# A change to a kernel

A Trainium2 kernel in raw Bass. Each change is traced through the code before it is run; then its result is given, and at the end why.

## The inputs

From the reference program:

~~~python
kernel_name = 'mk_seq_postln_d1_jaxref_r8_72d564'
_drawn_inputs = setup_inputs
def setup_inputs(seed: int=0):
    np.random.seed(seed)
    _w = jnp.asarray
    def _L0_attn_setup():
        import jax, jax.numpy as jnp
        import numpy as np
        EMBED_DIM = 256
        NUM_HEADS = 16
        HEAD_DIM = EMBED_DIM // NUM_HEADS
        BASE = 10000.0
        def rotate_half(x):
            half = x.shape[-1] // 2
            x1, x2 = (x[..., :half], x[..., half:])
            return jnp.concatenate([-x2, x1], axis=-1)
        def apply_rope(x, base=BASE):
            S, Dh = (x.shape[-2], x.shape[-1])
            inv_freq = 1.0 / base ** (jnp.arange(0, Dh, 2, dtype=jnp.float32) / Dh)
            t = jnp.arange(S, dtype=jnp.float32)
            freqs = jnp.einsum('i,j->ij', t, inv_freq)
            emb = jnp.concatenate([freqs, freqs], axis=-1)
            return x * jnp.cos(emb) + rotate_half(x) * jnp.sin(emb)
        key = jax.random.key(seed)
        ks = jax.random.split(key, 9)
        B, S, D = (2, 256, EMBED_DIM)
        xavier = lambda k, shape: jax.random.uniform(k, shape, jnp.float32, -1.0, 1.0) * float(np.sqrt(6.0 / (shape[0] + shape[1])))
        return {'x': jax.random.normal(ks[0], (B, S, D), jnp.float32), 'q_w': xavier(ks[1], (D, D)), 'k_w': xavier(ks[2], (D, D)), 'v_w': xavier(ks[3], (D, D)), 'q_b': jnp.zeros((D,), jnp.float32), 'k_b': jnp.zeros((D,), jnp.float32), 'v_b': jnp.zeros((D,), jnp.float32), 'out_w': xavier(ks[4], (D, D)), 'out_b': jnp.zeros((D,), jnp.float32)}
    _L0_attn_in = _L0_attn_setup()
    def _L0_ffn_setup():
        import jax, jax.numpy as jnp
        import numpy as np
        B, S, H, E, I, TOPK = (1, 128, 256, 16, 128, 2)
        SCALE = 1.0
        key = jax.random.key(seed)
        k0, k1, k2, k3 = jax.random.split(key, 4)
        hidden_states = jax.random.normal(k0, (B, S, H), dtype=jnp.float32)
        gate_w = jax.random.normal(k1, (E, H), dtype=jnp.float32) * 0.02
        gate_up_proj = jax.random.normal(k2, (E, H, 2 * I), dtype=jnp.float32) / np.sqrt(H)
        down_proj = jax.random.normal(k3, (E, I, H), dtype=jnp.float32) / np.sqrt(I)
        return {'hidden_states': hidden_states, 'gate_w': gate_w, 'gate_up_proj': gate_up_proj, 'down_proj': down_proj}
    _L0_ffn_in = _L0_ffn_setup()
    _d = {'L0_attn_x': _L0_attn_in['x'], 'L0_attn_q_w': _L0_attn_in['q_w'], 'L0_attn_k_w': _L0_attn_in['k_w'], 'L0_attn_v_w': _L0_attn_in['v_w'], 'L0_attn_q_b': _L0_attn_in['q_b'], 'L0_attn_k_b': _L0_attn_in['k_b'], 'L0_attn_v_b': _L0_attn_in['v_b'], 'L0_attn_out_w': _L0_attn_in['out_w'], 'L0_attn_out_b': _L0_attn_in['out_b'], 'L0_ffn_gate_w': _L0_ffn_in['gate_w'], 'L0_ffn_gate_up_proj': _L0_ffn_in['gate_up_proj'], 'L0_ffn_down_proj': _L0_ffn_in['down_proj']}
    _x0 = _d['L0_attn_x']
    _d['L0_attn_x'] = jax.random.normal(jax.random.fold_in(jax.random.key(seed), 1), (16, 256, 256), dtype=_x0.dtype)
    del _x0
    return _d
def setup_inputs(seed=0):
    import zlib
    import numpy as np
    out = dict(_drawn_inputs(seed))
    spreads = {'L0_attn_q_b': (0.0, 0.1),
     'L0_attn_k_b': (0.0, 0.1),
     'L0_attn_v_b': (0.0, 0.1),
     'L0_attn_out_b': (0.0, 0.1)}
    factors = {}
    for name, (base, spread) in spreads.items():
        noise = np.random.default_rng([zlib.crc32(name.encode()), seed]).standard_normal(out[name].shape)
        drawn = base * np.exp(spread * noise) if base else spread * noise
        out[name] = jnp.asarray(drawn.astype(out[name].dtype))
    for name, factor in factors.items():
        out[name] = (out[name] * factor).astype(out[name].dtype)
    return out
~~~

## The kernel

This version passes the check below. Parts that the changes do not touch are left out, as marked.

~~~python
from contextlib import ExitStack
import concourse.bass as bass
import numpy as np
from concourse import mybir
ALU = mybir.AluOpType
ACT = mybir.ActivationFunctionType
AX = mybir.AxisListType
F32 = mybir.dt.float32
BF16 = mybir.dt.bfloat16
F16 = mybir.dt.float16
I32 = mybir.dt.int32
U32 = mybir.dt.uint32
P = 128
B, S, D = 16, 256, 256
H, DH = 16, 16
E, I, TOPK = 16, 128, 2
TOK = B * S
TILES = TOK // P
KC = D // P
ST = S // P
EPS = 1e-5
# ... lines 22 to 24 left out
CAP = TOK + P
DEAD = NBLK - TOK * TOPK // P
SLOTS = E * CAP + DEAD * P
ROW = D + 2
GT = 4
GROUPS = TILES // GT
WARM_UP = 8
QROWS = 6 * DH
# ... lines 33 to 39 stand in the diff
NCONST = _at
UNITS = [
# ... lines 42 to 49 stand in the diff
]
NAMES = [u[1] for u in UNITS]
LAG = {u[1]: u[2] for u in UNITS}
BANK = {name: n % 2 for n, name in enumerate(NAMES)}
MAXLAG = 6
ITERATIONS = B + MAXLAG
ROUTE_STEPS = 6
def runs(i, lag):
    return 0 <= i - lag < B
def build(nc, x, xT, wqkT, wvT, woT, gateT, bqk, bv, bo, gup, down, const, pads, out):
# ... lines 60 to 62 left out
    xs_dram = nc.dram_tensor("xs_dram", (SLOTS, ROW), F32).ap()
    ys_dram = nc.dram_tensor("ys_dram", (TOK * TOPK + (E + DEAD) * P, D), F32).ap()
    ys_t = ys_dram[0:TOK * TOPK].rearrange("(t p k) d -> p t (k d)", p=P, k=TOPK)
    with ExitStack() as ctx:
        def sb(name, shape, dt=F32):
            return ctx.enter_context(nc.sbuf_tensor(name, shape, dt))
        def sem(name):
            return ctx.enter_context(nc.semaphore(name))
        cst = sb("cst", [P, NCONST])
# ... lines 72 to 78 stand in the diff
        wqk = sb("wqk", [P, KC, 2 * D])
# ... lines 80 to 97 stand in the diff
        max_twice = sb("max_twice", [P, ST, 2, 16])
        max_hi = sb("max_hi", [16, 2, S], BF16)
        mT = sb("mT", [16, 2, S], BF16)
        probs = sb("probs", [P, 4, 4, S])
        outT = sb("outT", [P, 2, 4, S])
# ... lines 103 to 107 left out
        moments = sb("moments", [P, ST, 2])
        vareps = sb("vareps", [P, ST])
        rstd = sb("rstd", [P, ST])
        shift = sb("shift", [P, ST])
        x1 = sb("x1", [P, TILES, ROW])
# ... lines 113 to 121 left out
        slot_i = sb("slot_i", [P, TILES, TOPK], I32)
# ... lines 123 to 125 left out
        wgu = sb("wgu", [P, KC, E, 2 * I])
        late = stacks[:].rearrange("p a b c h t -> p (a b c h t)").bitcast(F32)
        wgu_flat = wgu[:].rearrange("p c e f -> p c (e f)")
        wdn_flat = late[:, 0:E * D]
        wdn = wdn_flat.rearrange("p (e h) -> p e h", e=E)
        answers = [flat.rearrange("p (g a n) -> p g a n", g=GROUPS // 2, a=GT)
# ... lines 132 to 138 stand in the diff
        xgT = V_f[:, 0:2 * D].rearrange("p (u c t) -> p u c t", u=2, c=KC)
        sg = V_f[:, 2 * D:2 * D + 2 * I].rearrange("p (u i) -> p u i", u=2)
        inter = V_f[:, 2 * D + 2 * I:2 * D + 4 * I].rearrange("p (u i) -> p u i", u=2)
        interT = V_f[:, 2 * D + 4 * I:2 * D + 6 * I].rearrange("p (u t) -> p u t", u=2)
# ... lines 143 to 158 left out
        ps_score = ctx.enter_context(nc.psum_tensor("ps_score", [P, 2, 4, S], F32))
        ps_max = ctx.enter_context(nc.psum_tensor("ps_max", [P, 2, ST, S], F32))
        ps_unit = ctx.enter_context(nc.psum_tensor("ps_unit", [P, 2, 512], F32))
        s_const, s_wqk, s_w, s_experts = (sem("const_loaded"), sem("qk_weights_loaded"), sem("weights_loaded"),
                                          sem("experts_loaded"))
        s_setup, s_setup_pool = sem("setup_vector"), sem("setup_pool")
        s_xqk = [sem(f"xT_qk_loaded{u}") for u in range(2)]
        s_xv = [sem(f"xT_v_loaded{u}") for u in range(2)]
        s_xn = [sem(f"xn_loaded{u}") for u in range(2)]
        s_stack = [sem(f"stack_half_loaded{u}") for u in range(2)]
        s_mrows = [sem(f"max_rows_loaded{g}") for g in range(2)]
        filled = {n: sem(f"filled_{n}") for n in NAMES}
        emptied = {n: sem(f"emptied_{n}") for n in NAMES}
        s_score, s_exp = sem("score_pair_filled"), sem("exp_pair_done")
# ... lines 173 to 179 stand in the diff
        s_first = sem("first_expert_noted")
        s_route, s_chosen, s_running = sem("route_step"), sem("experts_chosen"), sem("running_sums")
        s_slot, s_scat = sem("slots_known"), sem("rows_placed")
        s_count, s_table, s_turned = sem("counts_filled"), sem("block_table_step"), sem("block_table_turned")
        s_of, s_answer = sem("experts_spread"), sem("answer_rows_known")
        s_pad, s_padded, s_be = sem("pad_rows_known"), sem("pad_rows_written"), sem("block_table_ready")
        s_weight = sem("top_weights_step")
        s_xg = [sem(f"rows_loaded{u}") for u in range(8)]
        s_xt, s_xte = sem("block_xT_filled"), sem("block_xT_emptied")
        s_gu, s_sg, s_in = sem("gate_up_filled"), sem("gate_silu_done"), sem("inter_done")
        s_it, s_ite = sem("interT_filled"), sem("interT_emptied")
        s_y, s_ye = sem("block_y_filled"), sem("block_y_emptied")
        s_ys = [sem(f"block_y_written{u}") for u in range(4)]
        s_yt = [sem(f"answers_loaded{g}") for g in range(GROUPS)]
        s_warm = sem("silu_table_loaded")
        s_zi, s_zn = sem("z_var_inverted"), sem("z_newton_step")
        s_z, s_zs, s_zm, s_zv, s_zr, s_o = (sem("z_step"), sem("z_stats"), sem("z_moments"), sem("z_var_eps"),
                                            sem("z_rstd"), sem("out_done"))
        s_out = [sem(f"out_written{u}") for u in range(2)]
        def unit(name, dt=F32):
            bank = ps_unit[:, BANK[name], :]
            return bank if dt == F32 else bank.bitcast(dt)
        def wait_bank(pe, i, name):
            n = NAMES.index(name)
            for back in range(1, len(UNITS) * (MAXLAG + 2)):
                m = n - back
                turn = i + (m // len(UNITS))
# ... lines 207 to 213 stand in the diff
        def was_emptied(engine, i, name):
# ... lines 215 to 252 stand in the diff
        def _(sp):
            sp.dma_start(xT_qk[:, 0], xT_c[:, :, 0:S]).then_inc(s_xqk[0], 16)
            sp.dma_start(wqk[:], wqkT.rearrange("(c p) n -> p c n", p=P)).then_inc(s_wqk, 16)
            sp.dma_start(bqk_sb[:], bqk).then_inc(s_wqk, 16)
            sp.dma_start(cst[:], const).then_inc(s_const, 16)
            for dst, src in ((wv[:], wvT.rearrange("(c p) n -> p c n", p=P)),
# ... lines 259 to 271 stand in the diff
                    if i >= 1:
                        sp.wait_ge(filled["qk1"], i)
                    sp.dma_start(xT_qk[:, 1 - u], xT_c[:, :, (i + 1) * S:(i + 2) * S]).then_inc(s_xqk[1 - u], 16)
                if runs(i, 1):
                    if i >= 3:
                        sp.wait_ge(filled["vv"], i - 2)
                    sp.dma_start(xT_v[:, 1 - u], xT_c[:, :, (i - 1) * S:i * S]).then_inc(s_xv[1 - u], 16)
                if runs(i, 3):
                    if i >= 5:
                        sp.wait_ge(s_xb, i - 4)
                    sp.dma_start(xn[:, 1 - u], x_t[:, (i - 3) * ST:(i - 2) * ST, :]).then_inc(s_xn[1 - u], 16)
                if i == 2:
                    sp.dma_start(xs_dram[E * CAP:, :], pads[E * P:, :]).then_inc(s_padded, 16)
                for n, at in enumerate(WGU_AT):
                    if at == i:
                        chunk, e = n // 2, (n % 2) * (E // 2)
                        sp.dma_start(wgu[:, chunk, e:e + E // 2],
# ... lines 289 to 303 stand in the diff
            sp.wait_ge(s_pad, 1)
            for e in range(0, E, 2):
                at = sp.value_load(pad_i[0:1, e:e + 1], min_val=0, max_val=E * CAP)
                sp.dma_start(xs_dram[bass.ds(at, P), :], pads[e * P:(e + 1) * P, :]).then_inc(s_padded, 16)
            def load(b, u8, first):
                at = sp.value_load(tab_i[0:1, 1, bass.ds(b, 1)], min_val=0, max_val=SLOTS - P)
# ... lines 310 to 312 left out
                sp.dma_start(xg[:, u8, :], xs_dram[bass.ds(at, P), :]).then_inc(s_xg[u8], 16)
            sp.wait_ge(s_be, 1)
            sp.wait_ge(s_padded, 16 * (E + 1))
            sp.wait_ge(s_scat, 16 * TOPK * TILES)
# ... lines 317 to 336 left out
        def _(pool):
            pool.memset(half_neg[:], -0.5).then_inc(s_setup_pool, 1)
            pool.memset(V[:], 0.0).then_inc(s_setup_pool, 1)
            pool.wait_ge(s_setup_pool, 2)
# ... lines 341 to 347 stand in the diff
                for t in range(ST):
                    n = ST * b + t
# ... lines 350 to 392 stand in the diff
                apart(pool)
                pool.indirect_dma_start(out=ys_dram,
                                        out_offset=bass.IndirectOffsetOnAxis(ap=answer_i[:, u4:u4 + 1], axis=0),
                                        in_=yb[:, u4, :], in_offset=None).then_inc(s_ys[u4], 16)
# ... lines 397 to 400 left out
        def _(act):
            def empty(i, name, dst, src):
                is_filled(act, i, name)
                nc.scalar.copy(dst, src).then_inc(emptied[name], 1)
            def exp(b, pair):
                slot = pair % 4
                act.wait_ge(s_score, 8 * b + pair + 1)
                if pair >= 4:
                    act.wait_ge(filled[f"pv{(pair - 4) // 2}"], b + 1)
# ... lines 410 to 415 stand in the diff
                    nc.scalar.activation(x1[:, ST * b + t, 0:D], y[:, t, :], ACT.Identity, scale=rstd[:, t:t + 1],
                                         bias=shift[:, t:t + 1]).then_inc(s_x1, 1)
            def maxima_twice(b, g):
                act.wait_ge(s_red, 16 * b + 8 * g + 8)
                nc.scalar.copy(max_twice[:, :, g].rearrange("p t (l h) -> p t l h", l=2),
                               negmax[:, :, g].unsqueeze(2).to_broadcast([P, ST, 2, 8])).then_inc(s_twice, 1)
            def first_expert(b):
                act.wait_ge(s_route, ROUTE_STEPS * b + 5)
                nc.scalar.copy(x1[:, ST * b:ST * b + ST, D + 1], best_i[:, :, 0]).then_inc(s_first, 1)
            for i in range(ITERATIONS):
                u = i % 2
                for step in range(8):
# ... lines 428 to 434 left out
                    for s, name, ulag in UNITS:
                        if s != step or not runs(i, ulag):
                            continue
                        if name[:2] == "pv":
                            g = int(name[2])
                            if i >= 5:
                                act.wait_ge(filled["tr1"], i - 4)
                            empty(i, name, outT[:, 1 - u, g, :], unit(name)[:, 0:S])
                        elif name[:2] == "mt":
                            g = int(name[2])
                            is_filled(act, i, name)
                            nc.scalar.copy(max_hi[:, g, :], unit(name)[0:16, 0:S]).then_inc(s_mhi, 1)
                            was_emptied(act, i, name)
                            act.dma_start(stacks[QROWS:SROWS, (u + ulag) % 2, 0, g],
                                          mT[:, g, :]).then_inc(s_mrows[g], 16)
                        elif name == "vv":
# ... lines 451 to 462 stand in the diff
                            empty(i, name, x1T[:], unit(name).rearrange("p (c t) -> p c t", c=KC))
                        elif name == "lg":
                            b = i - ulag
                            is_filled(act, i, name)
                            if b >= 1:
# ... lines 468 to 474 stand in the diff
            nc.scalar.activation(sg[:, 0, 0:1], half_neg[:, 0:1], ACT.Silu).then_inc(s_warm, 1)
            act.wait_ge(s_warm, 1)
            act.wait_ge(s_pad, 1)
            for e in range(1, E, 2):
                at = act.value_load(pad_i[0:1, e:e + 1], min_val=0, max_val=E * CAP)
                act.dma_start(xs_dram[bass.ds(at, P), :], pads[e * P:(e + 1) * P, :]).then_inc(s_padded, 16)
            def xT_out(b, u):
# ... lines 482 to 484 left out
                nc.scalar.copy(xgT[:, u].rearrange("p c t -> p (c t)"), ps_score[:, 0, 2 * u, :]).then_inc(s_xte, 1)
# ... lines 486 to 507 left out
        def _(dve):
            V_ = nc.vector
            V_.memset(ones16[:], 1.0).then_inc(s_setup, 1)
            pair = float(np.array([0x3F803F80], np.uint32).view(np.float32)[0])
# ... lines 512 to 518 stand in the diff
            dve.wait_ge(s_setup_pool, 4)
            def reduce_head(b, h):
                dve.wait_ge(s_max, 16 * b + h + 1)
                if b >= 1 and h % 8 == 0:
                    dve.wait_ge(s_twice, 2 * (b - 1) + h // 8 + 1)
                V_.tensor_reduce(negmax[:, :, h // 8, h % 8], ps_max[:, h % 2], X, ALU.max, negate=True).then_inc(s_red, 1)
            def unit_out(i, u, name):
# ... lines 526 to 535 stand in the diff
                    if b >= 1:
                        dve.wait_ge(s_mrows[g], 16 * b)
                    V_.scalar_tensor_tensor(out=mT[:, g, :], in0=max_hi[:, g, :], scalar=c("lower")[0:16, :],
                                            in1=unit(name)[0:16, 0:S], op0=ALU.mult, op1=ALU.add).then_inc(emptied[name], 1)
                elif name[:2] == "tr":
                    t = int(name[2])
                    sums = unit(name).rearrange("p (h j) -> p h j", j=32)
                    V_.reciprocal(inv[:, t, :], sums[:, :, DH:DH + 1].rearrange("p h j -> p (h j)")).then_inc(s_inv, 1)
                    dve.wait_ge(s_inv, ST * b + t + 1)
                    V_.tensor_tensor(attn[:, t].rearrange("p (h d) -> p h d", h=H), sums[:, :, 0:DH],
                                     inv[:, t, :].unsqueeze(2).to_broadcast([P, H, DH]), ALU.mult).then_inc(emptied[name], 1)
                elif name == "op":
                    dve.wait_ge(s_xb, b + 1)
                    if b >= 1:
                        dve.wait_ge(s_x1, ST * b)
                    V_.tensor_tensor(y[:], unit(name).rearrange("p (t d) -> p t d", t=ST), xb[:],
                                     ALU.add).then_inc(emptied[name], 1)
# ... lines 553 to 564 left out
            def route(b, n):
                at = ROUTE_STEPS * b
# ... lines 567 to 581 left out
                    V_.tensor_tensor(picked[:], c("expert").unsqueeze(1).unsqueeze(1).to_broadcast([P, ST, TOPK, E]),
                                     best_i[:, :, 0:TOPK].unsqueeze(3).to_broadcast([P, ST, TOPK, E]),
                                     ALU.is_equal).then_inc(s_route, 1)
                elif n == 7:
                    dve.wait_ge(s_route, at + 6)
                    if b >= 2:
                        dve.wait_ge(filled["ps"], b - 1)
                        dve.wait_ge(s_running, ST * (b - 1) + 1)
                    V_.tensor_tensor(chosen16[:, b % 2], picked[:, :, 0], picked[:, :, 1], ALU.add).then_inc(s_chosen, 1)
            for i in range(ITERATIONS):
                u = i % 2
                if i == 1:
                    dve.wait_ge(s_bias, 1)
                    V_.tensor_tensor(bo_sb[:], ps_max[:, 0, 0, :], bo_sb[:], ALU.add).then_inc(s_bo, 1)
                for step in range(8):
                    units = [name for s, name, lag in UNITS if s == step and runs(i, lag)]
                    for n in range(max(2, len(units))):
                        if n < 2 and runs(i, 2):
                            reduce_head(i - 2, 2 * step + n)
                        if n < 2 and runs(i, 5):
# ... lines 602 to 609 stand in the diff
                ins.then_inc(s_table, 1)
                dve.wait_ge(s_table, table_steps[0])
            dve.wait_ge(s_count, 1)
            V_.tensor_copy(pad_i[:], ps_max[0:1, 0, 0, 0:E]).then_inc(s_pad, 1)
            done(V_.tensor_tensor(blocks_i[:, 0], ps_max[:, 0, 0, 0:E], c("base"), ALU.subtract))
# ... lines 615 to 627 left out
            done(V_.tensor_scalar(turn16[:], c("ident"), tab_f[:, 4:5], None, ALU.mult))
# ... lines 629 to 704 left out
            def final(g):
                u = g % 2
                dve.wait_ge(s_zr, g + 1)
                root, var, half = z_rs[:, u], z_var[:, u], z_inv[:, u]
# ... lines 709 to 725 left out
        def _(pe):
            T = nc.tensor
            ident = c("ident")
            def scores(b, pair, par):
# ... lines 730 to 733 left out
                for n in range(2):
                    head = 2 * pair + n
                    for kt in range(ST):
                        mm = T.matmul(ps_score[:, pair % 2, 2 * n + kt, :],
                                      stacks[0:SROWS, par, 1, head // 8, head % 8, kt * P:(kt + 1) * P],
                                      stacks[0:SROWS, par, 0, head // 8, head % 8, :], start=True, stop=True)
                mm.then_inc(s_score, 1)
            def max_scores(b, head, par):
                if head % 8 == 0:
                    pe.wait_ge(s_stack[head // 8], 16 * STACK_DMAS * (b + 1))
                if 16 * b + head >= 2:
                    pe.wait_ge(s_red, 16 * b + head - 1)
                for qt in range(ST):
                    mm = T.matmul(ps_max[:, head % 2, qt, :],
                                  stacks[0:QROWS, par, 0, head // 8, head % 8, qt * P:(qt + 1) * P],
                                  stacks[0:QROWS, par, 1, head // 8, head % 8, :], start=True, stop=True)
                mm.then_inc(s_max, 1)
            def fill(i, name):
                b = i - LAG[name]
# ... lines 753 to 777 stand in the diff
                    for qt in range(ST):
                        mm = T.transpose(unit(name)[0:16, qt * P:(qt + 1) * P],
                                         max_twice[:, qt, g], ident)
                elif name[:2] == "pv":
                    g = int(name[2])
                    pe.wait_ge(s_exp, 8 * b + 2 * g + 2)
                    was_emptied(pe, b + LAG["vv"], "vv")
                    for kt in range(ST):
                        for n in range(4):
                            pair = 2 * g + n // 2
                            mm = T.matmul(unit(name)[32 * n:32 * n + 32, 0:S], V[:, par, kt, 4 * g + n, :],
                                          probs[:, pair % 4, 2 * (n % 2) + kt, :], start=(kt == 0), stop=(kt == ST - 1))
                elif name[:2] == "tr":
                    t = int(name[2])
                    was_emptied(pe, b + LAG["pv3"], "pv3")
                    for g in range(4):
                        mm = T.transpose(unit(name)[:, g * P:(g + 1) * P], outT[:, par, g, t * P:(t + 1) * P], ident)
                elif name in ("at", "xt"):
# ... lines 796 to 799 left out
                    for k in range(KC):
                        for t in range(ST):
                            rows = attn[:, t] if name == "at" else x1[:, ST * b + t, 0:D]
                            mm = T.transpose(unit(name)[:, k * S + t * P:k * S + (t + 1) * P],
                                             rows[:, k * P:(k + 1) * P], ident)
                elif name in ("op", "lg"):
                    before, lhs, wt, n = ("at", attnT, wo, D) if name == "op" else ("xt", x1T, gw, E)
                    was_emptied(pe, b + LAG[before], before)
                    for t in range(ST):
                        for k in range(KC):
                            mm = T.matmul(unit(name)[:, t * n:(t + 1) * n], lhs[:, k, t * P:(t + 1) * P], wt[:, k, :],
                                          start=(k == 0), stop=(k == KC - 1))
                elif name == "ps":
                    pe.wait_ge(s_chosen, b + 1)
                    pe.wait_ge(s_running, ST * b + ST)
                    place = unit(name)[:, 0:ST * E]
                    T.matmul(place, before16[:], chosen16[:, par].rearrange("p t e -> p (t e)"), start=True, stop=False)
                    mm = T.matmul(place, ones16[:], running16[:, ST * b:ST * b + ST].rearrange("p t e -> p (t e)"),
                                  start=False, stop=True)
                mm.then_inc(filled[name], 1)
            pe.wait_ge(s_wqk, 32)
            for i in range(ITERATIONS):
# ... lines 822 to 828 stand in the diff
                    mm.then_inc(s_bias, 1)
                if i == 2:
                    pe.wait_ge(s_bo, 1)
                for step in range(8):
                    units = [name for s, name, lag in UNITS if s == step and runs(i, lag)]
                    lag, pair = (3, step + 2) if step < 6 else (2, step - 6)
                    if runs(i, lag):
# ... lines 836 to 842 left out
            T.matmul(ps_max[:, 0, 0, 0:E], ones16[:], running16[:, TILES], start=True, stop=True).then_inc(s_count, 1)
            pe.wait_ge(s_table, 13)
            for n in range(2):
                mm = T.transpose(ps_score[0:1, 1, n, 0:P], tab_f[:, n:n + 1], ident)
# ... lines 847 to 856 left out
            def expert(b):
                return pe.value_load(tab_i[0:1, 0, bass.ds(b, 1)], min_val=0, max_val=(E - 1) * D)
            def blk(k, place):
# ... lines 860 to 863 left out
                if full or k < NBLK:
# ... lines 865 to 868 left out
                    for n in range(KC):
                        mm = T.transpose(ps_score[:, 0, 2 * u, n * P:(n + 1) * P], xg[:, u8, n * P:(n + 1) * P], ident)
                    mm.then_inc(s_xt, 1)
                if full or 0 <= k - 1 < NBLK:
# ... lines 873 to 876 left out
                    for n in range(KC):
                        mm = T.matmul(ps_score[:, 1, 2 * u, :], xgT[:, u, n, :],
# ... lines 879 to 904 left out
def constants():
    a = np.zeros((P, NCONST), np.float32)
    def put(name, v):
        lo, hi = CONST[name]
        a[:, lo:hi] = np.asarray(v, np.float32).reshape(-1, hi - lo)
    p = np.arange(P)
    put("ident", np.eye(P))
    put("before", p[:, None] < p[None, :])
    inv_freq = (np.float32(1.0) / np.float32(10000.0) ** (np.arange(0, DH, 2, dtype=np.float32) / np.float32(DH)))
    angle = (np.arange(S, dtype=np.float32)[:, None] * inv_freq.astype(np.float32)).astype(np.float32)
    cos, sin = np.cos(angle), np.sin(angle)
# ... lines 916 to 923 stand in the diff
    put("first", e * (CAP // P))
    put("base", e * CAP - (P - 1))
    put("answer", TOPK * (P * np.arange(TILES)[None, :] + p[:, None]))
    put("lower", np.where((p >= 8) & (p < 16), -1, 0))
    put("place", np.stack([p, P * p], 1))
# ... lines 929 to 934 left out
def kernel(L0_attn_x, L0_attn_q_w, L0_attn_k_w, L0_attn_v_w, L0_attn_q_b, L0_attn_k_b, L0_attn_v_b,
# ... lines 936 to 938 left out
    def arr(v):
        return np.ascontiguousarray(v)
    def by_dim(w):
        w = np.asarray(w)
        return w.reshape(2, 8, DH, -1).transpose(0, 2, 1, 3).reshape(w.shape)
    x = np.asarray(L0_attn_x).reshape(TOK, D)
    bqk = np.concatenate([by_dim(L0_attn_q_b), by_dim(L0_attn_k_b)])
    arrays = {
        "x": arr(x),
        "xT": arr(x.T),
        "wqkT": arr(np.concatenate([by_dim(L0_attn_q_w), by_dim(L0_attn_k_w)]).T),
# ... lines 950 to 956 stand in the diff
        "down": arr(L0_ffn_down_proj),
        "const": constants(),
        "pads": pad_rows(),
# ... lines 960 to 967 left out
~~~

## The check

Each version is built for the chip and then run in the instruction-level simulator with its race detector on. The run must end, and the outputs must be finite and agree with the reference within bounds. A version can fail by a data race, a semaphore race, a deadlock, NaN or inf, wrong values, a read of memory that it has not written, or a refusal by the build. The simulator fills memory that was never written with NaN and refuses most reads of bytes that still belong to an earlier tile.

## Change 1, to the kernel above

~~~diff
--- before.py
+++ after.py
@@ -33,7 +33,7 @@
 SROWS = QROWS + 2
 CONST = {}
 _at = 0
-for _name, _n in (("ident", P), ("before", P), ("cos", ST * P), ("sin", ST * P), ("expert", E),
+for _name, _n in (("ident", P), ("before", P), ("cos", S), ("sin", S), ("expert", E),
                   ("upto", E * E), ("first", E), ("base", E), ("place", 2), ("lower", 1), ("answer", TILES)):
     CONST[_name] = (_at, _at + _n)
     _at += _n
@@ -42,8 +42,8 @@
     (0, "qk0", 0), (0, "lg", 5), (0, "mt1", 3),
     (1, "tr0", 4), (1, "tr1", 4), (1, "pv0", 3),
     (2, "at", 4), (2, "pv1", 3), (2, "ps", 6),
-    (3, "tp0", 1), (3, "op", 4),
-    (4, "tp1", 1), (4, "qk1", 0), (4, "tp2", 1), (4, "mt0", 2),
+    (3, "op", 4),
+    (4, "qk1", 0), (4, "mt0", 2),
     (5, "pv2", 3),
     (6, "vv", 2),
     (7, "pv3", 3), (7, "xt", 4),
@@ -72,7 +72,6 @@
         def c(name):
             a, b = CONST[name]
             return cst[:, a:b]
-        ident16 = sb("ident16", [P, P], BF16)
         before16 = sb("before16", [P, P], F16)
         ones16 = sb("ones16", [P, P], F16)
         half_neg = sb("half_neg", [P, GT])
@@ -80,18 +79,16 @@
         wv = sb("wv", [P, KC, D])
         wo = sb("wo", [P, KC, D])
         gw = sb("gw", [P, KC, E])
-        bqk_sb = sb("bqk_sb", [P, 2 * D])
+        bqk_sb = sb("bqk_sb", [P, 4])
         bv_cols = sb("bv_cols", [P, KC, P])
         bo_sb = sb("bo_sb", [P, D])
         xT_qk = sb("xT_qk", [P, 2, KC, S])
         xT_v = sb("xT_v", [P, 2, KC, S])
         xn = sb("xn", [P, 2, ST, D])
         xb = sb("xb", [P, ST, D])
-        qk = sb("qk", [P, ST, 2 * D])
-        rope_a = sb("rope_a", [P, 2 * D])
-        rope_b = sb("rope_b", [P, 2 * D])
-        planes = sb("planes", [P, 2, ST, 3, 2 * D], BF16)
-        planesT = sb("planesT", [P, 4, 3, S], BF16)
+        rope_a = sb("rope_a", [P, 4, S])
+        rope_b = sb("rope_b", [P, 4, S])
+        planes = sb("planes", [P, 2, 4, 3, S], BF16)
         stacks = sb("stacks", [P, 2, 2, 2, 8, S], BF16)
         V = sb("V", [P, 2, ST, H, 32])
         negmax = sb("negmax", [P, ST, 2, 8])
@@ -132,7 +129,7 @@
                    for flat in (wgu[:].rearrange("p c e f -> p (c e f)"), late)]
         probs_f = probs[:].rearrange("p a b s -> p (a b s)")
         o = probs_f[:, 0:2 * GT * D].rearrange("p (u a h) -> p u a h", u=2, a=GT)
-        planes_f = planes[:].rearrange("p u t l n -> p (u t l n)").bitcast(F32)
+        planes_f = planes[:].rearrange("p u c l t -> p (u c l t)").bitcast(F32)
         z = planes_f[:, 0:2 * GT * D].rearrange("p (u a h) -> p u a h", u=2, a=GT)
         yb = planes_f[:, 2 * GT * D:2 * GT * D + 4 * D].rearrange("p (a h) -> p a h", a=4)
         V_f = V[:].rearrange("p u t h j -> p (u t h j)")
@@ -173,7 +170,10 @@
         s_max, s_red = sem("max_head_filled"), sem("max_head_reduced")
         s_twice, s_mhi = sem("max_twice_copied"), sem("max_high_part")
         s_bias, s_bo = sem("v_bias_projected"), sem("out_bias_ready")
-        s_rope = sem("rope_step")
+        s_cos = [sem(f"cos_product{j}") for j in range(2)]
+        s_swap = [sem(f"halves_swapped{j}") for j in range(2)]
+        s_rope = [sem(f"rope_step{j}") for j in range(2)]
+        s_high = [sem(f"rope_high_plane{j}") for j in range(2)]
         s_xb, s_inv = sem("x_with_bias"), sem("sums_inverted")
         s_stats, s_mom, s_ve, s_rstd, s_shift, s_x1 = (sem("ln_stats"), sem("ln_moments"), sem("ln_var_eps"),
                                                       sem("ln_rstd"), sem("ln_shift"), sem("x1_done"))
@@ -207,7 +207,11 @@
                 other = NAMES[m % len(UNITS)]
                 if BANK[other] == BANK[name] and runs(turn, LAG[other]):
                     if turn >= 0:
-                        pe.wait_ge(emptied[other], turn - LAG[other] + 1)
+                        b = turn - LAG[other]
+                        if other[:2] == "qk":
+                            pe.wait_ge(s_swap[int(other[2])], 4 * b + 4)
+                        else:
+                            pe.wait_ge(emptied[other], b + 1)
                     return
         def is_filled(engine, i, name):
             engine.wait_ge(filled[name], i - LAG[name] + 1)
@@ -215,38 +219,11 @@
             engine.wait_ge(emptied[name], i - LAG[name] + 1)
         def apart(engine):
             engine.nop(nofuse=True)
-        def rope(engine, ops, i, u, t):
-            n = 16 * i + 8 * t
-            cos = c("cos")[:, t * P:(t + 1) * P].unsqueeze(1).to_broadcast([P, 4, P])
-            sin = c("sin")[:, t * P:(t + 1) * P]
-            q4 = qk[:, t].rearrange("p (c n) -> p c n", c=4)
-            a4 = rope_a[:].rearrange("p (c n) -> p c n", c=4)
-            b4 = rope_b[:].rearrange("p (c n) -> p c n", c=4)
-            h = P // 2
-            if n > 0:
-                engine.wait_ge(s_rope, n)
-            engine.wait_ge(emptied[f"qk{t}"], i + 1)
-            ops.tensor_tensor(a4, q4, cos, ALU.mult).then_inc(s_rope, 1)
-            for lo, other in ((0, h), (h, 0)):
-                ops.tensor_tensor(b4[:, :, lo:lo + h], q4[:, :, other:other + h],
-                                  sin[:, lo:lo + h].unsqueeze(1).to_broadcast([P, 4, h]),
-                                  ALU.mult).then_inc(s_rope, 1)
-            engine.wait_ge(s_rope, n + 3)
-            ops.tensor_tensor(rope_a[:], rope_a[:], rope_b[:], ALU.add).then_inc(s_rope, 1)
-            if i >= 2:
-                engine.wait_ge(filled["tp2"], i - 1)
-            engine.wait_ge(s_rope, n + 4)
-            ops.tensor_scalar(planes[:, u, t, 0], rope_a[:], 1.0, 0.0, ALU.mult, ALU.add).then_inc(s_rope, 1)
-            engine.wait_ge(s_rope, n + 5)
-            ops.tensor_tensor(rope_b[:], rope_a[:], planes[:, u, t, 0], ALU.subtract).then_inc(s_rope, 1)
-            engine.wait_ge(s_rope, n + 6)
-            ops.tensor_scalar(planes[:, u, t, 1], rope_b[:], 1.0, 0.0, ALU.mult, ALU.add).then_inc(s_rope, 1)
-            engine.wait_ge(s_rope, n + 7)
-            ops.tensor_tensor(planes[:, u, t, 2], rope_b[:], planes[:, u, t, 1], ALU.subtract).then_inc(s_rope, 1)
         N_W_DMA = 5
         STACK_DMAS = 12
         WGU_AT = (0, 0, 4, 5)
         STACK_AT = (0, 3 * DH, 5 * DH)
+        ROPE = 5
         X = AX.X
         block = ctx.enter_context(nc.Block())
         @block.sync
@@ -259,13 +236,13 @@
                              (wo[:], woT.rearrange("(c p) n -> p c n", p=P)),
                              (gw[:], gateT.rearrange("(c p) n -> p c n", p=P)), (bv_cols[:], bv.rearrange("(c p) n -> p c n", p=P)), (bo_sb[:], bo)):
                 sp.dma_start(dst, src).then_inc(s_w, 16)
-            def stack_plane(b, u, hh, l):
-                for j in range(3 - l):
-                    at = STACK_AT[j] + l * DH
-                    sp.dma_start(stacks[at:at + DH, u, 0, hh], planesT[:, hh, l, :]).then_inc(s_stack[hh], 16)
+            def stack_plane(b, u, j, hh, l):
+                sp.wait_ge(s_high[j], b + 1)
+                if l:
+                    sp.wait_ge(s_rope[j], ROPE * b + 3 + l)
                 for n in range(3 - l):
-                    at = STACK_AT[l] + n * DH
-                    sp.dma_start(stacks[at:at + DH, u, 1, hh], planesT[:, 2 + hh, l, :]).then_inc(s_stack[hh], 16)
+                    at = STACK_AT[l] + n * DH if j else STACK_AT[n] + l * DH
+                    sp.dma_start(stacks[at:at + DH, u, j, hh], planes[:, u, 2 * j + hh, l, :]).then_inc(s_stack[hh], 16)
             for i in range(ITERATIONS):
                 u = i % 2
                 if runs(i + 1, 0):
@@ -289,15 +266,12 @@
                                      gup[e:e + E // 2, chunk * P:(chunk + 1) * P, :].rearrange("e p f -> p e f")
                                      ).then_inc(s_experts, 16)
                 if runs(i, 1):
-                    for l in range(3):
-                        was_emptied(sp, i, f"tp{l}")
-                        if l == 0 and runs(i, 3):
-                            sp.wait_ge(s_score, 8 * (i - 3) + 4)
-                        stack_plane(i - 1, 1 - u, 0, l)
-                    if runs(i, 3):
-                        sp.wait_ge(s_score, 8 * (i - 3) + 8)
-                    for l in range(3):
-                        stack_plane(i - 1, 1 - u, 1, l)
+                    for hh in range(2):
+                        if runs(i, 3):
+                            sp.wait_ge(s_score, 8 * (i - 3) + 4 * hh + 4)
+                        for j in range(2):
+                            for l in range(3):
+                                stack_plane(i - 1, 1 - u, j, hh, l)
                 if i == B + 2:
                     sp.wait_ge(s_score, 8 * B)
                     sp.dma_start(wdn, down.rearrange("e p h -> p e h")).then_inc(s_experts, 16)
@@ -341,7 +315,6 @@
             pool.memset(V[:, :, :, :, DH:DH + 1], 1.0).then_inc(s_setup_pool, 1)
             pool.wait_ge(s_const, 16)
             pool.tensor_copy(x1[:, :, D], c("answer")).then_inc(s_setup_pool, 1)
-            pool.wait_ge(s_w, 16 * N_W_DMA)
             pool.tensor_copy(running16[:, 0], c("first")).then_inc(s_running, 1)
             def running_sums(b):
                 pool.wait_ge(s_chosen, b + 1)
@@ -350,43 +323,70 @@
                     pool.wait_ge(s_running, n + 1)
                     pool.tensor_tensor(running16[:, n + 1], running16[:, n], chosen16[:, b % 2, t],
                                        ALU.add).then_inc(s_running, 1)
-            def place_rows(b):
+            def place_rows(b, t):
                 pool.wait_ge(s_slot, b + 1)
                 pool.wait_ge(s_first, b + 1)
-                for t in range(ST * b, ST * b + ST):
-                    for k in range(TOPK):
-                        pool.indirect_dma_start(out=xs_dram,
-                                                out_offset=bass.IndirectOffsetOnAxis(ap=slot_i[:, t, k:k + 1], axis=0),
-                                                in_=x1[:, t, :], in_offset=None).then_inc(s_scat, 16)
+                for k in range(TOPK):
+                    pool.indirect_dma_start(out=xs_dram,
+                                            out_offset=bass.IndirectOffsetOnAxis(ap=slot_i[:, ST * b + t, k:k + 1], axis=0),
+                                            in_=x1[:, ST * b + t, :], in_offset=None).then_inc(s_scat, 16)
+            def turn(b, j):
+                two = slice(2 * j, 2 * j + 2)
+                sin = c("sin").unsqueeze(1).to_broadcast([P, 2, S])
+                pool.wait_ge(s_swap[j], 4 * b + 4)
+                pool.tensor_tensor(rope_b[:, two], rope_b[:, two], sin, ALU.mult).then_inc(s_rope[j], 1)
+                pool.wait_ge(s_cos[j], 2 * b + 2)
+                pool.wait_ge(s_rope[j], ROPE * b + 1)
+                pool.tensor_tensor(rope_a[:, two], rope_a[:, two], rope_b[:, two], ALU.add).then_inc(s_rope[j], 1)
+            def split(b, u, j):
+                two = slice(2 * j, 2 * j + 2)
+                pool.wait_ge(s_high[j], b + 1)
+                pool.tensor_tensor(rope_b[:, two], rope_a[:, two], planes[:, u, two, 0], ALU.subtract).then_inc(s_rope[j], 1)
+                pool.wait_ge(s_rope[j], ROPE * b + 3)
+                pool.tensor_scalar(planes[:, u, two, 1], rope_b[:, two], 1.0, 0.0, ALU.mult, ALU.add).then_inc(s_rope[j], 1)
+                pool.wait_ge(s_rope[j], ROPE * b + 4)
+                pool.tensor_tensor(planes[:, u, two, 2], rope_b[:, two], planes[:, u, two, 1],
+                                   ALU.subtract).then_inc(s_rope[j], 1)
+            def residual(b, u):
+                pool.wait_ge(s_xn[u], 8 * (b - u) + 16)
+                if b >= 1:
+                    pool.wait_ge(emptied["op"], b)
+                else:
+                    pool.wait_ge(s_bo, 1)
+                pool.tensor_tensor(xb[:], xn[:, u], bo_sb[:].unsqueeze(1).to_broadcast([P, ST, D]),
+                                   ALU.add).then_inc(s_xb, 1)
+            def scale_and_shift(b):
+                pool.wait_ge(s_mom, ST * b + ST)
+                pool.tensor_scalar(vareps[:], moments[:, :, 1], 1.0, EPS, ALU.mult, ALU.add).then_inc(s_ve, 1)
+                if b >= 1:
+                    pool.wait_ge(s_x1, ST * b)
+                pool.tensor_scalar(shift[:], moments[:, :, 0], -1.0, 0.0, ALU.mult, ALU.add).then_inc(s_ve, 1)
+                pool.wait_ge(s_ve, 2 * b + 2)
+                pool.tensor_tensor(rstd[:], vareps[:], half_neg[:, 0:ST], ALU.pow).then_inc(s_rstd, 1)
+                pool.wait_ge(s_rstd, b + 1)
+                pool.tensor_tensor(shift[:], shift[:], rstd[:], ALU.mult).then_inc(s_shift, 1)
             for i in range(ITERATIONS):
                 u = i % 2
                 if runs(i, 6):
                     running_sums(i - 6)
                 if runs(i, 4):
-                    b = i - 4
-                    pool.wait_ge(s_xn[u], 8 * (b - u) + 16)
-                    if b >= 1:
-                        pool.wait_ge(emptied["op"], b)
-                    else:
-                        pool.wait_ge(s_bo, 1)
-                    pool.tensor_tensor(xb[:], xn[:, u], bo_sb[:].unsqueeze(1).to_broadcast([P, ST, D]),
-                                       ALU.add).then_inc(s_xb, 1)
-                if runs(i, 0) and i > 0:
-                    rope(pool, pool, i, u, 0)
+                    residual(i - 4, u)
+                if runs(i, 0):
+                    if i == 0:
+                        pool.wait_ge(s_const, 16)
+                    turn(i, 0)
+                if runs(i, 6):
+                    place_rows(i - 6, 0)
+                if runs(i, 0):
+                    split(i, u, 0)
+                if runs(i, 6):
+                    place_rows(i - 6, 1)
+                if runs(i, 0):
+                    turn(i, 1)
                 if runs(i, 4):
-                    pool.wait_ge(s_mom, ST * b + ST)
-                    pool.tensor_scalar(vareps[:], moments[:, :, 1], 1.0, EPS, ALU.mult, ALU.add).then_inc(s_ve, 1)
-                    if b >= 1:
-                        pool.wait_ge(s_x1, ST * b)
-                    pool.tensor_scalar(shift[:], moments[:, :, 0], -1.0, 0.0, ALU.mult, ALU.add).then_inc(s_ve, 1)
-                    pool.wait_ge(s_ve, 2 * b + 2)
-                    pool.tensor_tensor(rstd[:], vareps[:], half_neg[:, 0:ST], ALU.pow).then_inc(s_rstd, 1)
-                    pool.wait_ge(s_rstd, b + 1)
-                    pool.tensor_tensor(shift[:], shift[:], rstd[:], ALU.mult).then_inc(s_shift, 1)
-                if runs(i, 0) and i > 0:
-                    rope(pool, pool, i, u, 1)
-                if runs(i, 6):
-                    place_rows(i - 6)
+                    scale_and_shift(i - 4)
+                if runs(i, 0):
+                    split(i, u, 1)
             def place_answers(b, u4):
                 pool.wait_ge(s_answer, b + 1)
                 pool.wait_ge(s_ye, b + 1)
@@ -410,6 +410,13 @@
                 elif b >= 1:
                     act.wait_ge(filled[f"pv{(pair + 4) // 2}"], b)
                 nc.scalar.activation(probs[:, slot], ps_score[:, pair % 2], ACT.Exp, scale=SCALE).then_inc(s_exp, 1)
+            def high_plane(b, u, j):
+                act.wait_ge(s_rope[j], ROPE * b + 2)
+                if b >= 2:
+                    for half in s_stack:
+                        act.wait_ge(half, 16 * STACK_DMAS * (b - 1))
+                two = slice(2 * j, 2 * j + 2)
+                nc.scalar.copy(planes[:, u, two, 0], rope_a[:, two]).then_inc(s_high[j], 1)
             def normalise(b):
                 act.wait_ge(s_shift, b + 1)
                 for t in range(ST):
@@ -451,12 +458,19 @@
                             if i - ulag >= 2:
                                 act.wait_ge(filled["pv3"], i - ulag - 1)
                             empty(i, name, V[:, u, :, :, 0:DH], unit(name).rearrange("p (t h d) -> p t h d", t=ST, h=H))
-                        elif name[:2] == "tp":
-                            l = int(name[2])
-                            if i >= 2:
-                                for half in s_stack:
-                                    act.wait_ge(half, 16 * STACK_DMAS * (i - 1))
-                            empty(i, name, planesT[:, :, l, :], unit(name, BF16).rearrange("p (c t) -> p c t", c=4))
+                        elif name[:2] == "qk":
+                            j = int(name[2])
+                            is_filled(act, i, name)
+                            act.wait_ge(s_cos[j], 2 * i + 2)
+                            if i >= 1:
+                                act.wait_ge(s_rope[j], ROPE * i)
+                            h = P // 2
+                            for part in range(2):
+                                n = 2 * j + part
+                                for lo, other in ((0, h), (h, 0)):
+                                    nc.scalar.activation(rope_b[lo:lo + h, n, :],
+                                                         unit(name)[other:other + h, part * S:part * S + S], ACT.Identity,
+                                                         bias=bqk_sb[other:other + h, n:n + 1]).then_inc(s_swap[j], 1)
                         elif name == "at":
                             empty(i, name, attnT[:], unit(name).rearrange("p (c t) -> p c t", c=KC))
                         elif name == "xt":
@@ -468,7 +482,11 @@
                                 act.wait_ge(s_route, ROUTE_STEPS * (b - 1) + 1)
                             nc.scalar.activation(sig[:], unit(name)[:, 0:ST * E].rearrange("p (t e) -> p t e", t=ST),
                                                  ACT.Exp, scale=-1.0).then_inc(emptied[name], 1)
-                    if step == 5 and runs(i, 4):
+                    if step == 2 and runs(i, 0):
+                        high_plane(i, u, 0)
+                    if step == 5 and runs(i, 0):
+                        high_plane(i, u, 1)
+                    if step == 6 and runs(i, 4):
                         normalise(i - 4)
                     if step == 4 and runs(i, 5):
                         first_expert(i - 5)
@@ -512,7 +530,6 @@
             k_rows = stacks[QROWS:P, :, 1].rearrange("p a c h t -> p a (c h t)").bitcast(F32)
             V_.memset(k_rows, pair).then_inc(s_setup, 1)
             dve.wait_ge(s_const, 16)
-            V_.tensor_copy(ident16[:], c("ident")).then_inc(s_setup, 1)
             V_.tensor_copy(before16[:], c("before")).then_inc(s_setup, 1)
             dve.wait_ge(s_wqk, 32)
             dve.wait_ge(s_w, 16 * N_W_DMA)
@@ -526,10 +543,14 @@
                 b = i - LAG[name]
                 is_filled(dve, i, name)
                 if name[:2] == "qk":
-                    t = int(name[2])
+                    j = int(name[2])
                     if i >= 1:
-                        dve.wait_ge(s_rope, 16 * (b - 1) + 8 * t + 3)
-                    V_.tensor_tensor(qk[:, t], unit(name), bqk_sb[:], ALU.add).then_inc(emptied[name], 1)
+                        dve.wait_ge(s_rope[j], ROPE * (i - 1) + 3)
+                    for part in range(2):
+                        n = 2 * j + part
+                        V_.scalar_tensor_tensor(out=rope_a[:, n, :], in0=unit(name)[:, part * S:part * S + S],
+                                                scalar=bqk_sb[:, n:n + 1], in1=c("cos"), op0=ALU.add,
+                                                op1=ALU.mult).then_inc(s_cos[j], 1)
                 elif name[:2] == "mt":
                     g = int(name[2])
                     dve.wait_ge(s_mhi, 2 * b + g + 1)
@@ -602,8 +623,6 @@
                             route(i - 5, 2 * step + n)
                         if n < len(units) and units[n][:2] in ("qk", "mt", "tr", "op", "ps"):
                             unit_out(i, u, units[n])
-                            if i == 0:
-                                rope(dve, V_, 0, 0, int(units[n][2]))
             table_steps = [0]
             def done(ins):
                 table_steps[0] += 1
@@ -753,25 +772,18 @@
                 par = b % 2
                 wait_bank(pe, i, name)
                 if name[:2] == "qk":
-                    t = int(name[2])
+                    j = int(name[2])
                     pe.wait_ge(s_xqk[par], 8 * (b - par) + 16)
-                    for k in range(KC):
-                        mm = T.matmul(unit(name), xT_qk[:, par, k, t * P:(t + 1) * P], wqk[:, k, :],
-                                      start=(k == 0), stop=(k == KC - 1))
+                    for n in range(2 * j, 2 * j + 2):
+                        for k in range(KC):
+                            mm = T.matmul(unit(name)[:, (n % 2) * S:(n % 2) * S + S], wqk[:, k, n * P:(n + 1) * P],
+                                          xT_qk[:, par, k, :], start=(k == 0), stop=(k == KC - 1))
                 elif name == "vv":
                     pe.wait_ge(s_xv[par], 8 * (b - par) + 16)
                     for t in range(ST):
                         for k in range(KC):
                             mm = T.matmul(unit(name)[:, t * D:(t + 1) * D], xT_v[:, par, k, t * P:(t + 1) * P],
                                           wv[:, k, :], start=(k == 0), stop=(k == KC - 1))
-                elif name[:2] == "tp":
-                    l = int(name[2])
-                    out4 = unit(name, BF16).rearrange("p (c t) -> p c t", c=4)
-                    pe.wait_ge(s_rope, 16 * b + 16)
-                    for t in range(ST):
-                        for q in range(4):
-                            mm = T.transpose(out4[:, q, t * P:(t + 1) * P], planes[:, par, t, l, q * P:(q + 1) * P],
-                                             ident16[:])
                 elif name[:2] == "mt":
                     g = int(name[2])
                     pe.wait_ge(s_twice, 2 * b + g + 1)
@@ -822,7 +834,7 @@
                 if i == 1:
                     pe.wait_ge(s_w, 16 * N_W_DMA)
                     pe.wait_ge(s_const, 16)
-                    pe.wait_ge(s_setup, 4)
+                    pe.wait_ge(s_setup, 3)
                     pe.wait_ge(s_setup_pool, 4)
                     for k in range(KC):
                         mm = T.matmul(ps_max[:, 0, 0, :], bv_cols[:, k, :], wo[:, k, :], start=(k == 0), stop=(k == KC - 1))
@@ -916,8 +928,7 @@
     cos = np.concatenate([cos, cos], 1)
     sin = np.concatenate([-sin, sin], 1)
     for name, v in (("cos", cos), ("sin", sin)):
-        v = np.repeat(v.reshape(ST, P, DH, 1), 8, axis=3).transpose(1, 0, 2, 3)
-        put(name, v.reshape(P, ST * P))
+        put(name, np.repeat(v.T, 8, axis=0))
     e = np.arange(E)
     put("expert", e)
     put("upto", e[None, :] <= e[:, None])
@@ -950,7 +961,7 @@
         "wvT": arr(np.asarray(L0_attn_v_w).T),
         "woT": arr(np.asarray(L0_attn_out_w).T),
         "gateT": arr(np.asarray(L0_ffn_gate_w).T),
-        "bqk": arr(np.broadcast_to(bqk, (P, 2 * D))),
+        "bqk": arr(bqk.reshape(4, P).T),
         "bv": arr(np.broadcast_to(np.asarray(L0_attn_v_b)[:, None], (D, P))),
         "bo": arr(np.broadcast_to(np.asarray(L0_attn_out_b), (P, D))),
         "gup": arr(L0_ffn_gate_up_proj),
~~~

### Trace

1. Hunks in order.
 - CONST: the cos/sin widths change from `ST * P` to `S`, both 256.
 - UNITS: tp0..tp2 are removed, leaving 16 units; BANK is recomputed.
 - Buffers: ident16, qk and planesT are removed. bqk_sb becomes [P,4], rope_a/rope_b become [P,4,S], and planes becomes [P,2,4,3,S].
 - Semaphores: s_rope becomes the pairs s_cos, s_swap, s_rope and s_high.
 - wait_bank: qk banks now release on s_swap.
 - SP: stack_plane reads planes directly and waits on s_high and s_rope.
 - Pool: turn/split replace rope, and place_rows is split by t. The s_w wait goes.
 - ACT: gains the half swap and high_plane, loses the tp copy, and normalise moves to step 6.
 - DVE: fused bias and cos product.
 - PE: the qk matmul operands are exchanged, and the tp transposes go.
 - Host: new tables and bias layout.

2. Banks. The order is qk0, lg, mt1, tr0, tr1, pv0, at, pv1, ps, op, qk1, mt0, pv2, vv, pv3, xt, so qk0 and qk1 are in bank 0. Does `pe.wait_ge(s_swap[int(other[2])], 4 * b + 4)` cover both readers of a qk bank? Each b makes 2 parts times 2 halves, which is 4 swaps. ACT first does `act.wait_ge(s_cos[j], 2 * i + 2)`, so DVE's two reads are over before ACT reads. The release therefore covers both engines, and ACT and DVE never share the bank at one time.

3. QK matmul. `wqk[:, k, n*P:(n+1)*P]` against `xT_qk[:, par, k, :]` gives [128, 256] in columns (n%2)*256. The second group's start clears the bits of the whole bank, but the first group has already closed, and the Trainium skill's PSUM page says that only bits are cleared, not data. The numbers stand.

4. Values. by_dim puts row dim*8+head in each 128-row chunk, so rows 0..63 are dims 0..7. `np.repeat(v.T, 8, axis=0)` gives row p the table of dim p//8, shape [128,256], which matches the put width. rope_b[0:64] takes q[64:128] plus its own bias rows, times -sin; the upper half takes q[0:64] times +sin. This is rotate_half. `bqk.reshape(4, P).T` gives column n for chunk n. The arithmetic is right.

5. Operand legality. The DVE scalar_tensor_tensor has one PSUM input, one SBUF input and a [P,1] scalar. The ACT swap reads PSUM at partition 64 with bias at 64 and writes SBUF at 0, or the reverse, with 64 partitions each. Pool touches SBUF only. PE waited `s_wqk, 32` before the first fill, so bqk_sb is in place for ACT through filled. Nothing here is refused on the printed rules.

6. rope_a and rope_b reuse. Pool makes five s_rope increments per b: multiply, add, subtract, round, subtract. DVE rewrites rope_a after `ROPE * (i - 1) + 3`. That third step itself waited s_high, so ACT's read and Pool's last read are both done. ACT rewrites rope_b after `ROPE * i`, which is all five. Both closed.

7. Removed waits. Pool lost the s_w wait. bo_sb's first Pool read is in residual(0), behind s_bo, which DVE raises after its own s_w wait. s_setup now has three printed increments (ones16, k_rows, before16), and PE waits for 3. Any wait on s_setup in the left-out lines cannot be judged.

8. Pool order for deadlock. In iteration i: turn(i,0), place_rows(i-6,0), split(i,0), place_rows(i-6,1), turn(i,1), scale_and_shift(i-4), split(i,1). ACT's high_plane runs at steps 2 and 5 and normalise at step 6. split(i,0) needs step 2; turn(i,1) needs qk1 at step 4; s_shift is needed at step 6, after op at step 3. The route lines behind s_slot are left out; the printed ones show no cycle.

9. planes reuse. high_plane(b) writes planes[u] after s_stack reaches 192*(b-1) on both halves. STACK_DMAS is 12 per half: 3+2+1 for j=0 and the same for j=1. So blocks 0..b-2 are read out, and slot u was last used by b-2. The count itself is right for double buffering.

10. Now the semaphore behind that count. The removed tp copy made ACT wait `16 * STACK_DMAS * (i - 1)` before filling planesT for block i-1: all stack DMAs of every earlier block had landed before the next block's could be issued. Does anything still keep block n's DMAs off s_stack while block n-1's are in flight? Both increment the same s_stack[hh].

11. Steady state, SP iteration i, block i-1, hh=0. SP waits `s_score, 8 * (i - 3) + 4`, pair 3 of batch i-3, which PE issues at iteration i step 1. At step 0 of that iteration PE should run head 0 of batch i-2 (matching DVE's `reduce_head(i - 2, 2 * step + n)`; the PE call itself is left out). Its max_scores waits s_stack[0] >= 192*(i-1), so block i-2 has landed. For hh=1, pair 7 at step 5 follows head 8 at step 4, which waits s_stack[1] >= 192*(i-1). So the score waits restore the order for i >= 3.

12. First trips. At i=1 SP issues block 0's 12 DMAs per half. At i=2, `if runs(i, 3)` is false, so there is no score wait. Block 1's DMAs need s_high[j] >= 2 and s_rope[j] up to 10. s_high reaches 2 in ACT's high_plane(1), where `if b >= 2` is false, so there is no s_stack wait. turn(1), split(1), the qk matmuls of batch 1 and DVE's products are all in iteration 1, where no lag-2 work runs, so none of them waits for s_stack. SP's own wait is `filled["qk1"]` >= 2, also iteration 1.

13. So block 0's and block 1's DMAs can be in flight together on s_stack[0] and s_stack[1]. PE's max_scores(0, 0) waits s_stack[0] >= 192, and high_plane(2) waits both halves >= 192. With part of block 0 outstanding, increments from block 1 can make up 192. Does sharing the SP queue order them? The skill's DMA page says completion is not FIFO per issuing engine, and that two DMAs in flight on one semaphore let a threshold pass early. It does not close. The wait for 192 can be met by different increments, and PE would then read stacks[.., 0, ..] bytes not guaranteed to have landed.

14. Correction to step 9: the count is right, yet at b=2 the wait does not prove block 0 read out, for the same reason.

15. Weighing. Layout, banks, PSUM release and rope buffers hold. The fault met first is s_stack: for blocks 0 and 1 the ordering went with the tp wait, and the score wait replaces it only from i=3. A timed run would probably still give correct numbers, since block 1's planes come a whole iteration later, but a race check that looks at ordering should report the shared semaphore. A data race on stacks is the same fault's consequence. The forecast is a semaphore race.

Verdict before the run: it fails with a semaphore race (chance of passing: 17 in 100).

### Result

The version failed with a semaphore race.

~~~text
SemaphoreRace: SP (I-116) increments semaphore 112:stack_half_loaded0 from 192 to 208 and is not ordered after PE (I-6051)'s wait for it >= 192, which can be met by SP (I-68) (incremented it to 16), SP (I-69) (incremented it to 32), SP (I-70) (incremented it to 48), SP (I-73) (incremented it to 64), SP (I-74) (incremented it to 80), SP (I-77) (incremented it to 96), SP (I-79) (incremented it to 112), SP (I-80) (incremented it to 128), SP (I-81) (incremented it to 144), SP (I-84) (incremented it to 160), SP (I-85) (incremented it to 176), SP (I-88) (incremented it to 192) and also by SP (I-69) (incremented it to 32), SP (I-70) (incremented it to 48), SP (I-73) (incremented it to 64), SP (I-74) (incremented it to 80), SP (I-77) (incremented it to 96), SP (I-79) (incremented it to 112), SP (I-80) (incremented it to 128), SP (I-81) (incremented it to 144), SP (I-84) (incremented it to 160), 
~~~

## Trying a fix

Steps 12 and 13 found this fault. I-116 raises `s_stack[0]` from 192 to 208, block 1's first increment there, unordered after PE's wait for 192 and after block 0's twelve DMAs. The listed alternative drops I-68 and is then cut off. SP must await each half's earlier blocks.

~~~diff
--- before.py
+++ after.py
@@ -268,4 +268,6 @@
                 if runs(i, 1):
                     for hh in range(2):
+                        if i >= 2:
+                            sp.wait_ge(s_stack[hh], 16 * STACK_DMAS * (i - 1))
                         if runs(i, 3):
                             sp.wait_ge(s_score, 8 * (i - 3) + 4 * hh + 4)
~~~

At i = 2 SP now waits for 192 on each half, so block 1's increments follow all twelve that PE and `high_plane(2)` count. Later waits, 192 * (i - 1), cover exactly the blocks issued before, so each can be met and none closes a cycle. The score waits stay and still guard the reuse of `stacks`. The remaining risk is a second fault hidden by this one, perhaps in the left-out lines; the counts around the new rope semaphores appear sound. Chance of passing: 84 in 100.

The patched version passed the check.

The pass confirms that the wait on `s_stack[hh]` cures the fault: block 1's DMAs now follow all of block 0's on each half. The patched version was not run on a chip. It gives up the overlap of those two blocks' DMAs within a half. "SP must await each half's earlier blocks" is too strong: a separate semaphore for each of the two blocks in flight, with the waits changed to match, would also keep block 1's increments out of block 0's count. From i=3 the score waits likely gave this order already, as step 11 argues over a left-out PE call, so there the line likely repeats it.

## Why change 1 failed

For a wait for at least a count, an increment outside that count that could stand in for a counted one is safe only when ordered after the wait or after the counted increments. The Trainium skill's DMA page warns that DMAs in flight on one semaphore can meet a threshold early. Before the change, SP waited through `was_emptied` for `tp` copies that ACT held until both halves had landed.

On a chip the same page reports stale reads from this pattern, so harm is possible if a block 0 DMA lags; not run.

The trace in hindsight. The forecast of the trace was right, and steps 12 and 13 decided it. Step 9's "So blocks 0..b-2 are read out" does not follow at b=2, and step 14 corrects it. Step 11 leaned on the left-out PE call for step 0, and step 15's "would probably still give correct numbers" is a guess, not run. Step 14's consequence, `high_plane(2)` overwriting planes on an early 192, has the same cause; in the patched version that count can come only from block 0. The patched version keeps the rest of the change, so its pass settles for the simulator step 7's unseen `s_setup` waits and step 8's unseen route order.

To carry over. When a change removes a staging copy, list every wait that the copy carried, and check the first trips, where lag conditions skip the later waits, for two blocks' DMAs in flight on one semaphore.
